# Final scatter reworked so the first `HEAD` chunks go straight from the resident results, plus a shorter hand-over between the second and third phases

A Trainium2 kernel in raw Bass, reviewed for correctness before it was run.

## The reference

~~~python
import numpy as np
import jax
import jax.numpy as jnp
def _softmax(x, axis=-1):
    return jax.nn.softmax(x, axis=axis)
def _gelu(x):
    return jax.nn.gelu(x, approximate=True)
def _silu(x):
    return jax.nn.silu(x)
def _sigmoid(x):
    return jax.nn.sigmoid(x)
def _layernorm(x, axis=-1, eps=1e-05):
    m = jnp.mean(x, axis=axis, keepdims=True)
    v = jnp.var(x, axis=axis, keepdims=True)
    return (x - m) / jnp.sqrt(v + eps)
def _scatter_add(tgt, idx, src, axis=0):
    return tgt.at[idx].add(src)
def _segment_sum(src, seg, n):
    return jax.ops.segment_sum(src, seg, n)
kernel_name = 'mk_gnn_resnorm_d2_gnn_r64_720a10'
def setup_inputs(seed: int=0):
    np.random.seed(seed)
    _w = jnp.asarray
    def _rec_inputs():
        import jax
        import jax.numpy as jnp
        _gk = jax.random.key(seed)
        x = -0.000202 + 1 * jax.random.normal(jax.random.fold_in(_gk, 1), (100000, 64), jnp.float32)
        src = jax.random.randint(jax.random.fold_in(_gk, 2), (25000,), 0, 100000, jnp.int32)
        dst = jnp.minimum((100000 * jax.random.uniform(jax.random.fold_in(_gk, 3), (25000,)) ** 2.0).astype(jnp.int32), 99999)
        _o = jnp.argsort(dst, stable=True)
        src = src[_o]
        dst = dst[_o]
        edge_attr_16 = 0.000196303 + 1.00016 * jax.random.normal(jax.random.fold_in(_gk, 12), (25000, 16), jnp.float32)
        return (x, src, dst, edge_attr_16)
    x, src, dst, edge_attr_16 = _rec_inputs()
    def _L0_gnn_setup():
        import jax, jax.numpy as jnp
        import numpy as np
        N = 100000
        E = 25000
        H = 64
        EF = 16
        EPS = 1e-05
        def _layer_norm(x, gamma, beta):
            mu = jnp.mean(x, axis=-1, keepdims=True)
            var = jnp.mean(jnp.square(x - mu), axis=-1, keepdims=True)
            return (x - mu) * jax.lax.rsqrt(var + EPS) * gamma + beta
        key = jax.random.key(seed)
        ks = jax.random.split(key, 12)
        s = 0.05
        return {'node_features': jax.random.normal(ks[0], (N, H), jnp.float32), 'edge_index': jax.random.randint(ks[1], (2, E), 0, N, dtype=jnp.int64), 'edge_features': jax.random.normal(ks[2], (E, EF), jnp.float32), 'W_m1': jax.random.normal(ks[3], (2 * H + EF, H), jnp.float32) * s, 'b_m1': jnp.zeros((H,), jnp.float32), 'W_m2': jax.random.normal(ks[4], (H, H), jnp.float32) * s, 'b_m2': jnp.zeros((H,), jnp.float32), 'W_u1': jax.random.normal(ks[5], (2 * H, H), jnp.float32) * s, 'b_u1': jnp.zeros((H,), jnp.float32), 'W_u2': jax.random.normal(ks[6], (H, H), jnp.float32) * s, 'b_u2': jnp.zeros((H,), jnp.float32), 'gamma': jnp.ones((H,), jnp.float32), 'beta': jnp.zeros((H,), jnp.float32)}
    _L0_gnn_all = _L0_gnn_setup()
    _L0_gnn_in = {k: v for k, v in _L0_gnn_all.items() if k in ('W_m1', 'b_m1', 'W_m2', 'b_m2', 'W_u1', 'b_u1', 'W_u2', 'b_u2', 'gamma', 'beta')}
    del _L0_gnn_all
    def _L1_gnn_setup():
        import jax, jax.numpy as jnp
        import numpy as np
        N_NODES = 100000
        N_EDGES = 25000
        IN_F, HID_F, OUT_F = (64, 64, 64)
        key = jax.random.key(seed)
        ks = jax.random.split(key, 9)
        return {'x': jax.random.normal(ks[0], (N_NODES, IN_F), dtype=jnp.float32), 'src': jax.random.randint(ks[1], (N_EDGES,), 0, N_NODES, dtype=jnp.int64), 'dst': jax.random.randint(ks[2], (N_EDGES,), 0, N_NODES, dtype=jnp.int64), 'W_self1': jax.random.normal(ks[3], (IN_F, HID_F), dtype=jnp.float32) * (1.0 / np.sqrt(IN_F)), 'W_neigh1': jax.random.normal(ks[4], (IN_F, HID_F), dtype=jnp.float32) * (1.0 / np.sqrt(IN_F)), 'b1': jnp.zeros((HID_F,), dtype=jnp.float32), 'W_self2': jax.random.normal(ks[5], (HID_F, OUT_F), dtype=jnp.float32) * (1.0 / np.sqrt(HID_F)), 'W_neigh2': jax.random.normal(ks[6], (HID_F, OUT_F), dtype=jnp.float32) * (1.0 / np.sqrt(HID_F)), 'b2': jnp.zeros((OUT_F,), dtype=jnp.float32)}
    _L1_gnn_all = _L1_gnn_setup()
    _L1_gnn_in = {k: v for k, v in _L1_gnn_all.items() if k in ('W_self1', 'W_neigh1', 'b1', 'W_self2', 'W_neigh2', 'b2')}
    del _L1_gnn_all
    return {'x': x, 'src': src, 'dst': dst, 'edge_attr_16': edge_attr_16, 'L0_gnn_W_m1': _L0_gnn_in['W_m1'], 'L0_gnn_b_m1': _L0_gnn_in['b_m1'], 'L0_gnn_W_m2': _L0_gnn_in['W_m2'], 'L0_gnn_b_m2': _L0_gnn_in['b_m2'], 'L0_gnn_W_u1': _L0_gnn_in['W_u1'], 'L0_gnn_b_u1': _L0_gnn_in['b_u1'], 'L0_gnn_W_u2': _L0_gnn_in['W_u2'], 'L0_gnn_b_u2': _L0_gnn_in['b_u2'], 'L0_gnn_gamma': _L0_gnn_in['gamma'], 'L0_gnn_beta': _L0_gnn_in['beta'], 'L1_gnn_W_self1': _L1_gnn_in['W_self1'], 'L1_gnn_W_neigh1': _L1_gnn_in['W_neigh1'], 'L1_gnn_b1': _L1_gnn_in['b1'], 'L1_gnn_W_self2': _L1_gnn_in['W_self2'], 'L1_gnn_W_neigh2': _L1_gnn_in['W_neigh2'], 'L1_gnn_b2': _L1_gnn_in['b2']}
def reference(x, src, dst, edge_attr_16, L0_gnn_W_m1, L0_gnn_b_m1, L0_gnn_W_m2, L0_gnn_b_m2, L0_gnn_W_u1, L0_gnn_b_u1, L0_gnn_W_u2, L0_gnn_b_u2, L0_gnn_gamma, L0_gnn_beta, L1_gnn_W_self1, L1_gnn_W_neigh1, L1_gnn_b1, L1_gnn_W_self2, L1_gnn_W_neigh2, L1_gnn_b2):
    import jax
    import jax.numpy as jnp
    def _L0_gnn_ref(node_features, edge_index, edge_features, W_m1, b_m1, W_m2, b_m2, W_u1, b_u1, W_u2, b_u2, gamma, beta):
        import jax, jax.numpy as jnp
        import numpy as np
        N = 100000
        E = 25000
        H = 64
        EF = 16
        EPS = 1e-05
        def _layer_norm(x, gamma, beta):
            mu = jnp.mean(x, axis=-1, keepdims=True)
            var = jnp.mean(jnp.square(x - mu), axis=-1, keepdims=True)
            return (x - mu) * jax.lax.rsqrt(var + EPS) * gamma + beta
        src_idx = edge_index[0]
        dst_idx = edge_index[1]
        h_src = node_features[src_idx]
        h_dst = node_features[dst_idx]
        msg_in = jnp.concatenate([h_dst, h_src, edge_features], axis=1)
        messages = jax.nn.relu(msg_in @ W_m1 + b_m1) @ W_m2 + b_m2
        aggregated = jax.ops.segment_sum(messages, dst_idx, num_segments=node_features.shape[0])
        upd_in = jnp.concatenate([node_features, aggregated], axis=1)
        updated = jax.nn.relu(upd_in @ W_u1 + b_u1) @ W_u2 + b_u2
        return _layer_norm(node_features + updated, gamma, beta)
    def _L1_gnn_ref(x, src, dst, W_self1, W_neigh1, b1, W_self2, W_neigh2, b2):
        import jax, jax.numpy as jnp
        import numpy as np
        N_NODES = 100000
        N_EDGES = 25000
        IN_F, HID_F, OUT_F = (64, 64, 64)
        N = x.shape[0]
        deg = jax.ops.segment_sum(jnp.ones(dst.shape, dtype=x.dtype), dst, num_segments=N)
        inv_deg = jnp.where(deg > 0, 1.0 / jnp.maximum(deg, 1.0), 0.0)[:, None]
        def sage_conv(h, W_s, W_n, b):
            agg = jax.ops.segment_sum(h[src], dst, num_segments=N) * inv_deg
            return h @ W_s + agg @ W_n + b
        h = jax.nn.relu(sage_conv(x, W_self1, W_neigh1, b1))
        return sage_conv(h, W_self2, W_neigh2, b2)
    edge_index = jnp.stack([src, dst])
    x = _layernorm(x + _L0_gnn_ref(x, edge_index, edge_attr_16, L0_gnn_W_m1, L0_gnn_b_m1, L0_gnn_W_m2, L0_gnn_b_m2, L0_gnn_W_u1, L0_gnn_b_u1, L0_gnn_W_u2, L0_gnn_b_u2, L0_gnn_gamma, L0_gnn_beta), axis=-1)
    x = _layernorm(x + _L1_gnn_ref(x, src, dst, L1_gnn_W_self1, L1_gnn_W_neigh1, L1_gnn_b1, L1_gnn_W_self2, L1_gnn_W_neigh2, L1_gnn_b2), axis=-1)
    return x
_drawn_inputs = setup_inputs
def setup_inputs(seed=0):
    import zlib
    import numpy as np
    out = dict(_drawn_inputs(seed))
    spreads = {'L0_gnn_b_m1': (0.0, 2.0),
     'L0_gnn_b_m2': (0.0, 2.0),
     'L0_gnn_b_u1': (0.0, 0.546),
     'L0_gnn_b_u2': (0.0, 0.1),
     'L0_gnn_gamma': (1.0, 0.2),
     'L0_gnn_beta': (0.0, 0.1),
     'L1_gnn_b1': (0.0, 0.1),
     'L1_gnn_b2': (0.0, 0.1)}
    factors = {'edge_attr_16': 8.0, 'L0_gnn_W_m1': 8.0, 'L0_gnn_W_m2': 8.0}
    for name, (base, spread) in spreads.items():
        noise = np.random.default_rng([zlib.crc32(name.encode()), seed]).standard_normal(out[name].shape)
        drawn = base * np.exp(spread * noise) if base else spread * noise
        out[name] = jnp.asarray(drawn.astype(out[name].dtype))
    for name, factor in factors.items():
        out[name] = (out[name] * factor).astype(out[name].dtype)
    return out
~~~

## The kernel before

This version passed the check below.

Parts that the change does not touch are left out, as marked.

~~~python
from contextlib import ExitStack
import concourse.bass as bass
from concourse import mybir
P = 128
H = 64
EPS = 1e-5
BANK = 512
RING = 4
UNROLL = 4
ALU = mybir.AluOpType
ACT = mybir.ActivationFunctionType
F32 = mybir.dt.float32
BF16 = mybir.dt.bfloat16
I32 = mybir.dt.int32
AX_X = mybir.AxisListType.X
class Step:
    def __init__(self, eng, k, base, kept, stride=UNROLL):
        self.eng, self.k, self.base, self.kept, self.stride = eng, k, base, kept, stride
    def back(self, n):
        return Step(self.eng, self.k, self.base - n, self.kept, self.stride)
    def pair(self):
        return [Step(self.eng, self.k, 2 * self.base + i, self.kept, 2 * self.stride) for i in range(2)]
# ... lines 23 to 30 left out
    def done(self, lag=0, each=1, ring=1):
        add = each * ((self.base - lag) // ring + 1)
        if self.k is None:
            return max(add, 0)
        assert add > 0 and self.stride % ring == 0
        key = (each * self.stride // ring, add)
        if key not in self.kept:
            self.kept[key] = self.eng.snap(self.k * key[0] + add)
        return self.kept[key]
    def slot(self, ring):
        return self.base % ring
def all_steps(eng, first, count, body, peel):
    assert (count - peel) % UNROLL == 0
    for i in range(peel):
        body(Step(eng, None, first + i, {}))
    with eng.Fori(0, (count - peel) // UNROLL) as k:
        kept = {}
        for i in range(UNROLL):
            body(Step(eng, k, first + peel + i, kept))
def written_out(eng, first, count, body):
    for i in range(count):
        body(Step(eng, None, first + i, {}))
def within(count):
    def run(stage, c):
        if c.k is not None or 0 <= c.base < count:
            stage(c)
    return run
def build_gnn(nc, x, src, dst, edge_attr, W_m1, b_m1, W_m2, b_m2, W_u1, b_u1, W_u2, b_u2, gamma, beta,
              W_self1, W_neigh1, b_1, W_self2, W_neigh2, b_2, out):
    N = x.shape[0]
    E = src.shape[0]
    EF = edge_attr.shape[1]
    TC = 4
    EC = TC * P
    NCH = -(-E // EC)
    EP = NCH * EC
    NT = EP // P
    TA = NT // 2
    DT, DT3 = 6, 4
    DC, DC3 = DT * P, DT3 * P
    DW = DT * H
    assert NT % 2 == 0 and TA <= P and E % 100 == 0
    NTP = NT + 2 * TC
    Q0 = NCH + 3
    T0 = Q0 + NCH + 3
    NPAIR = (NCH + 1) // 2
    ND = T0 + NPAIR + -(-(N - T0 * DC - NPAIR * DC3) // DC)
    OVER = (ND - NPAIR) * DC + NPAIR * DC3 - N
    assert 0 <= OVER < DC and ND > T0 + NPAIR
    END = ND + 3
    LOOPED3 = 1 + (NPAIR - 4) // UNROLL * UNROLL
    assert END >= T0 + NPAIR and ND % 2 == 1 and (NCH - 1) * EC <= E
    LATE = Q0
    dense, edge = within(ND), within(NCH)
    OP, PIECES, LEFT = 125, 10, 5
    OT, OW = E // OP, E // PIECES
    OWP = LEFT << (OW // LEFT - 1).bit_length()
    assert OP * OT == E and PIECES * OW == E and E % 4 == 0 and E < 1 << 22
    NOWHERE = 1 << 20
    assert N < NOWHERE
    def scratch(name, shape, dt):
        return nc.dram_tensor(name, shape, dt, kind="Internal").ap()
    dst_line = scratch("dst_line", (EP + 2,), I32)
    src_line = scratch("src_line", (EP,), I32)
    ea_rows = scratch("ea_rows", (EP, EF), F32)
    same_line = scratch("same_line", (EP,), F32)
    count_line = scratch("count_line", (EP,), F32)
    inv_line = scratch("inv_line", (EP,), F32)
    row_of_node = scratch("row_of_node", (N, 1), I32)
    x1_rows = scratch("x1_rows", (2 * EP, H), F32)
    h1_rows = scratch("h1_rows", (2 * EP, H), F32)
    with ExitStack() as ctx:
        def sb(name, shape, dt=F32):
            return ctx.enter_context(nc.sbuf_tensor(name, shape, dt))
        def sem(name):
            return ctx.enter_context(nc.semaphore(name))
        def sems(name, n):
            return [sem(f"{name}{i}") for i in range(n)]
        def bank(name):
            return ctx.enter_context(nc.psum_tensor(name, [P, BANK], F32))
# ... lines 111 to 145 left out
        SRC, DSTG, SIDX, ENUM = range(4)
# ... lines 147 to 243 left out
        def width(s):
            return (DT3 if T0 <= s.base < T0 + NPAIR else DT) * H
        def tiles(ap):
            return ap.rearrange("p (t f) -> p t f", f=H)
        def halves(ap):
# ... lines 249 to 256 left out
        def _(sp):
# ... lines 258 to 267 left out
            NP_ = EP - E
# ... lines 269 to 309 left out
            def dense_rows(dram, s):
# ... lines 311 to 317 left out
                return dram[bass.ds(at, rows), :].rearrange("(p t) f -> p (t f)", p=P)
            def edge_rows(dram, c, base):
                return dram[bass.ds(c.value(EC, base), EC), :].rearrange("(t p) f -> p t f", p=P)
            def edge_line(dram, c):
# ... lines 322 to 343 left out
            def store_count(c):
                at = edge_line(count_line, c)
                sp.wait_ge(m_agg_sb, c.done())
                sp.dma_start(at, m_agg[H:H + 1, c.slot(2)]).then_inc(count_stored[c.slot(2)], 16)
            def store_ends(table, rows, done, stored, c):
                at_d, at_s = edge_rows(table, c, 0), edge_rows(table, c, EP)
                v = halves(rows[:, c.slot(2)])
# ... lines 351 to 359 left out
            def phase1(s):
# ... lines 361 to 365 left out
                dense(store_dense, s.back(3))
            all_steps(sp, 0, NCH - UNROLL, phase1, peel=1 + UNROLL)
            written_out(sp, NCH - UNROLL, UNROLL + 1, phase1)
            pair = lambda ap: ap.rearrange("(q n) -> q n", q=TA)
            for q in range(2):
                sp.wait_ge(count_stored[q], 16 * ((NCH + 1 - q) // 2))
            sp.dma_start(counts[:, :], pair(count_line)).then_inc(counts_in, 16)
            written_out(sp, NCH + 1, Q0 - NCH - 1, phase1)
            sp.wait_ge(counts_inv, 1)
            sp.dma_start(pair(inv_line), counts[:, :]).then_inc(inv_stored, 16)
            def load_lines(c, into, agg_done):
                same_at, inv_at = edge_line(same_line, c), edge_line(inv_line, c)
                sp.wait_ge(agg_done, c.done(2))
                sp.sem_inc(lines_cleared, 1)
                sp.dma_start(same[0:H, c.slot(2)], to_all(same_at, H)).then_inc(into[c.slot(2)], 16)
                sp.dma_start(inv[:, c.slot(2)], to_all(inv_at, H)).then_inc(into[c.slot(2)], 16)
# ... lines 382 to 387 left out
            for q in range(2):
                sp.wait_ge(x1_stored[q], 32 * ((NCH + 1 - q) // 2))
            written_out(sp, 0, 3, load_x1)
            sp.wait_ge(inv_stored, 16)
            written_out(sp, 0, 2, q_lines)
            def only_dense(s):
                dense(load_dense, s.back(-2))
                dense(store_dense, s.back(3))
            def phase2(s):
                c = s.back(Q0)
                dense(load_dense, s.back(-2))
                edge(store_h1, c.back(2))
                edge(load_x1, c.back(-3))
                if c.base > 0:
                    edge(q_lines, c.back(-1))
                dense(store_dense, s.back(3))
            all_steps(sp, Q0, NCH - UNROLL, phase2, peel=1 + UNROLL)
            written_out(sp, Q0 + NCH - UNROLL, UNROLL - 1, phase2)
            written_out(sp, NCH - 3, 2, store_h1)
            written_out(sp, Q0 + NCH - 1, 1, only_dense)
            written_out(sp, NCH - 1, 1, store_h1)
            written_out(sp, Q0 + NCH, T0 - Q0 - NCH - 1, only_dense)
            for q in range(2):
                sp.wait_ge(h1_stored[q], 32 * ((NCH + 1 - q) // 2))
            def load_h1(c):
                at = edge_rows(h1_rows, c, 0)
                sp.wait_ge(t_T_ps, c.done(RING))
                sp.dma_start(halves(er[:, c.slot(RING)])[:, :, 1], at).then_inc(t_h1_in[c.slot(RING)], 16)
            def load_t_x1(c):
                at = edge_rows(x1_rows, c, 0)
                sp.wait_ge(t_r_sb, c.done(RING))
                sp.dma_start(tiles(t_x1[:, c.slot(RING)]), at).then_inc(t_h1_in[c.slot(RING)], 16)
            def load_pair(v):
                A, B = v.pair()
                for c in (A, B):
                    edge(load_h1, c)
                for c in (A, B):
                    edge(load_t_x1, c)
            def load_pair_lines(v):
                A, B = v.pair()
                for c in (A, B):
                    edge(t_lines, c)
            load_pair(Step(sp, None, 0, {}))
            load_pair_lines(Step(sp, None, 0, {}))
            written_out(sp, T0 - 1, 1, only_dense)
            def phase3(s):
                load_pair(s.back(T0 - 1))
                load_pair_lines(s.back(T0 - 1))
                dense(load_dense, s.back(-2))
                dense(store_dense, s.back(3))
            all_steps(sp, T0, LOOPED3, phase3, peel=1 + UNROLL)
            written_out(sp, T0 + LOOPED3, END - T0 - LOOPED3, phase3)
        @block.gpsimd
        def _(pool):
# ... lines 442 to 444 left out
            pool.wait_ge(pool_consts, 1)
            nc.gpsimd.affine_select(out=ident[:, :], in_=ident[:, :], compare_op=ALU.not_equal, fill=1.0, base=0,
                                    pattern=[[-1, P]], channel_multiplier=1).then_inc(pool_consts, 1)
            nc.gpsimd.iota(edges[:, ENUM, :], pattern=[[P, NTP]], base=0, channel_multiplier=1).then_inc(pool_consts, 1)
            bound_of = {n: pool.to_reg(n) for n in (N - 1, 2 * EP - 1, EP)}
            def order_edges():
                G = nc.gpsimd
# ... lines 452 to 465 left out
                with pool.Fori(0, PIECES) as j:
                    pool.dma_start(line_raw[:, :], dst[bass.ds(j * OW, OW)].partition_broadcast(OP)).then_inc(own_in, 16)
                    pool.wait_ge(own_in, pool.snap(j * 16 + 16 + 48))
                    pool.sem_inc(pool_cleared, 1)
# ... lines 470 to 498 left out
                with pool.Fori(0, OT) as t:
# ... lines 500 to 504 left out
                    for table, ix, rows in ((col(src_line), 0, s_int[:, 2:3]), (col(dst_line), 1, s_int[:, 3:4]),
                                            (ea_rows, 0, s_ea[:, :])):
                        pool.indirect_dma_start(table, bass.IndirectOffsetOnAxis(s_int[:, ix:ix + 1], 0), rows, None,
                                                bounds_check=bound_of[EP], oob_is_err=False).then_inc(rows_moved, 16)
                    pool.wait_ge(rows_moved, pool.snap(t * 48 + 48))
                    pool.sem_inc(pool_cleared, 1)
            def gather(into, table, index, bound, s):
                pool.indirect_dma_start(into, None, table, bass.IndirectOffsetOnAxis(index, 0),
                                        bounds_check=bound_of[bound], oob_is_err=False).then_inc(s, 16)
            def landed(stored, each, ring, steps=NCH):
                for r in range(ring):
# ... lines 516 to 521 left out
            with pool.Else():
                pool.sem_inc(pool_cleared, 1)
            pool.sem_inc(ordered, 1)
            def phase1(c):
                v, ix, r = halves(er[:, c.slot(RING)]), ix1[:, c.slot(RING)], c.slot(RING)
                pool.wait_ge(ix1_ready, c.done())
                pool.wait_ge(m_T_ps, c.done(RING))
                pool.sem_inc(pool_cleared, 1)
                for t in range(TC):
                    gather(v[:, t, 0], x, ix[:, SRC, t:t + 1], N - 1, er_in[r])
                    gather(v[:, t, 1], x, ix[:, DSTG, t:t + 1], N - 1, er_in[r])
                if c.k is None and c.base == 0:
                    pool.wait_ge(fill_out, 16)
                for t in range(TC):
                    pool.indirect_dma_start(row_of_node, bass.IndirectOffsetOnAxis(ix[:, SIDX, t:t + 1], 0),
                                            ix[:, ENUM, t:t + 1], None, bounds_check=bound_of[N - 1],
                                            oob_is_err=False).then_inc(rows_set[r], 16)
            all_steps(pool, 0, NCH, phase1, peel=1 + UNROLL)
            landed(rows_set, 16 * TC, RING)
            def find_rows(c):
                pool.wait_ge(ix2_ready, c.done())
                pool.wait_ge(rows_found, c.done(RING))
                pool.sem_inc(pool_cleared, 1)
                for t in range(TC):
                    gather(slots[:, c.slot(RING), t:t + 1], row_of_node, ix2[:, c.slot(RING), SRC, t:t + 1], N - 1, slots_in[c.slot(RING)])
            written_out(pool, 0, RING, find_rows)
            landed(x1_stored, 32, 2)
            def phase2(c):
                pool.wait_ge(rowix_ready, c.done())
                pool.wait_ge(q_T_ps, c.done(RING))
                pool.sem_inc(pool_cleared, 1)
                for t in range(TC):
                    gather(halves(er[:, c.slot(RING)])[:, t, 0], x1_rows, rowix[:, c.slot(RING), t:t + 1], 2 * EP - 1,
                           q_er_in[c.slot(RING)])
                edge(find_rows, c.back(-RING))
            all_steps(pool, 0, NCH - UNROLL, phase2, peel=1 + UNROLL)
            written_out(pool, NCH - UNROLL, UNROLL, phase2)
            def gather_h1(c):
                pool.wait_ge(ix_h1_ready, c.done())
                pool.wait_ge(t_T_ps, c.done(RING))
                pool.sem_inc(pool_cleared, 1)
                for t in range(TC):
                    gather(halves(er[:, c.slot(RING)])[:, t, 0], h1_rows, ix_h1[:, c.slot(RING), t:t + 1], 2 * EP - 1,
                           t_er_in[c.slot(RING)])
            landed(h1_stored, 32, 2)
            all_steps(pool, 0, NCH, gather_h1, peel=1 + UNROLL)
            def scatter_out(c):
                pool.wait_ge(rows_staged, c.done())
                pool.sem_inc(pool_cleared, 1)
                for t in range(TC):
                    pool.indirect_dma_start(out, bass.IndirectOffsetOnAxis(ix_out[:, c.slot(RING), t:t + 1], 0),
                                            tiles(t_out[:, c.slot(RING)])[:, t], None, bounds_check=bound_of[N - 1],
                                            oob_is_err=False).then_inc(rows_scattered[c.slot(RING)], 16)
            def dense_landed(c):
                at = c.value(1, 0)
                stored = [pool.value_load(stored_by[0:1, q, bass.ds(at, 1)], min_val=16, max_val=16 * (ND + 1) // 2)
                          for q in range(2)]
                for q in range(2):
                    pool.wait_ge(out_stored[q], stored[q])
                pool.sem_inc(pool_cleared, 1)
            def scatter_next(c):
                if c.base % UNROLL == 1:
                    dense_landed(c.back(1 - UNROLL))
                scatter_out(c)
            pool.wait_ge(stored_by_ready, 1)
            dense_landed(Step(pool, None, 0, {}))
            written_out(pool, 0, 1, scatter_out)
            all_steps(pool, 1, NCH - 1 - UNROLL, scatter_next, peel=UNROLL)
            landed(out_stored, 16, 2, ND)
            written_out(pool, NCH - UNROLL, UNROLL, scatter_out)
            landed(rows_scattered, 16 * TC, RING)
        @block.tensor
        def _(pe):
            mm, tr = nc.tensor.matmul, nc.tensor.transpose
            pe.wait_ge(pool_consts, 2)
            pe.wait_ge(falls_ready, 1)
            tr(psE[0][:, 0:P], falls_lane[:, :], ident[:, :]).then_inc(falls_T, 1)
            pe.wait_ge(rowf_ready, 1)
            for kind in range(3):
                for a in range(2):
                    last = tr([psF[0], psF[1], psG[0]][kind][:, a * TA:(a + 1) * TA], rowf[:, kind, a], ident[0:TA, 0:TA])
            last.then_inc(edgesT, 1)
            pe.wait_ge(weights_in, 16 * 31)
            tr(psM[0][0:H, 0:H + 1], w_m2[:, :], ident[0:H + 1, 0:H + 1]).then_inc(w_m2T_ps, 1)
            pe.wait_ge(w_m2T_sb, 1)
            mm(psM[1][0:H + 1, 0:H], w_m2T[:, :], w_u1n[:, :], start=True, stop=True).then_inc(w_comb_ps, 1)
            pe.wait_ge(w_comb_sb, 1)
            pe.wait_ge(setup_dve, 1)
            pe.wait_ge(edges_ready, 1)
            def transposes(ps, rows, done, cols=BANK):
                for k in range(cols // P):
                    last = tr(ps[:, k * P:(k + 1) * P], rows[:, k * P:(k + 1) * P], ident[:, :])
                last.then_inc(done, 1)
            def add_bias(ps, which, cols=BANK):
                return mm(ps[:, 0:cols], pick[:, :], bias3[:, which, 0:cols], start=True, stop=False, skip_group_check=True)
            def rows_out(ps, pairs, done, cols=BANK):
                for k in range(cols // P):
                    for n, (lhsT, w) in enumerate(pairs):
                        last = mm(ps[:, k * P:(k + 1) * P], lhsT[:, k * P:(k + 1) * P], w, start=False,
                                  stop=(k == cols // P - 1 and n == len(pairs) - 1), skip_group_check=True)
                last.then_inc(done, 1)
# ... lines 623 to 671 left out
            def m_u(c):
                pe.wait_ge(m_agg_sb, c.done())
                ps = psM[c.slot(2)]
                mm(ps[:, :], bd_u1[:, :], m_xT[:, c.slot(2)], start=True, stop=False)
                mm(ps[:, :], w_comb[:, :], m_agg[:, c.slot(2)], start=False, stop=True).then_inc(m_u_ps, 1)
            def n_r(c):
                pe.wait_ge(n_U_sb, c.done())
# ... lines 679 to 683 left out
            def n_sc(c):
                pe.wait_ge(n_sT_sb, c.done())
                add_bias(psM[c.slot(2)], 1)
                rows_out(psM[c.slot(2)], [(n_sT, bd_c[:, :])], n_sc_ps)
            def q_in(c):
                pe.wait_ge(q_er_in[c.slot(RING)], c.done(0, 16 * TC, RING))
                pe.wait_ge(q_x1_in[c.slot(RING)], c.done(0, 16, RING))
                pe.wait_ge(q_T_sb, c.done(2))
                transposes(psM[c.slot(2)], er[:, c.slot(RING)], q_T_ps)
            def q_hidden(c):
                pe.wait_ge(q_T_sb, c.done())
                pe.wait_ge(q_mean_sb, c.done())
# ... lines 696 to 714 left out
            def phase1(s):
# ... lines 716 to 728 left out
                edge(m_hidden, s)
            all_steps(pe, 0, NCH, phase1, peel=1 + UNROLL)
            written_out(pe, NCH, Q0 - NCH, phase1)
            def phase2(s):
                c = s.back(Q0)
                edge(q_hidden, c.back(2))
                dense(f_in, s)
                dense(g_in, s.back(2))
                dense(g_o, s.back(3))
                dense(f_yT, s.back(1))
                edge(q_in, c.back(1))
                dense(f_u, s)
                dense(f_sc, s.back(1))
                dense(g_hp, s.back(2))
                dense(f_r, s)
            def phase3(s):
                A, B = s.back(T0).pair()
                dense(g_o, s.back(3))
                edge(t_in, A)
                edge(t_in, B)
                dense(g_in, s.back(2))
                dense(f_in, s)
                dense(f_u, s)
                dense(g_hp, s.back(2))
                dense(f_yT, s.back(1))
                dense(f_r, s)
                edge(t_o, A)
                dense(f_sc, s.back(1))
                edge(t_o, B)
            all_steps(pe, Q0, NCH - UNROLL, phase2, peel=1 + UNROLL)
            written_out(pe, Q0 + NCH - UNROLL, UNROLL - 1, phase2)
            written_out(pe, NCH - 3, 1, q_hidden)
            written_out(pe, NCH - 2, 1, q_in)
            written_out(pe, NCH - 2, 1, q_hidden)
            written_out(pe, Q0 + NCH - 1, 1, phase3)
            written_out(pe, NCH - 1, 1, q_in)
            written_out(pe, NCH - 1, 1, q_hidden)
            written_out(pe, Q0 + NCH, T0 - Q0 - NCH, phase3)
            all_steps(pe, T0, LOOPED3, phase3, peel=1 + UNROLL)
            written_out(pe, T0 + LOOPED3, END - T0 - LOOPED3, phase3)
        @block.scalar
        def _(act):
            A = nc.scalar.activation
            act.wait_ge(weights_in, 16 * 31)
            act.wait_ge(setup_dve, 1)
            def copy(into, ps, src_sem, done, s):
                act.wait_ge(src_sem, s.done())
                A(into, ps, ACT.Copy).then_inc(done, 1)
            def relu(into, ps, bias, src_sem, done, s):
                act.wait_ge(src_sem, s.done())
                A(into, ps, ACT.Relu, bias=bias).then_inc(done, 1)
            def square(into, of, src_sem, done, s):
                act.wait_ge(src_sem, s.done())
                A(into, of, ACT.Square).then_inc(done, 1)
            def std(into, var, src_sem, done, s):
                act.wait_ge(src_sem, s.done())
# ... lines 785 to 845 left out
            written_out(act, NCH, Q0 - NCH, phase1)
            def q_T_copy(c):
                act.wait_ge(q_h_ps, c.done(1))
                act.wait_ge(q_agg_sb, c.done(1))
                copy(q_T[:, :], psM[c.slot(2)][:, :], q_T_ps, q_T_sb, c)
            def q_relu(c):
                act.wait_ge(h1_stored[c.slot(2)], c.done(2, 32, 2))
                act.wait_ge(q_h_ps, c.done())
                A(q_h[:, c.slot(2)], psE[c.slot(2)][:, :], ACT.Relu).then_inc(q_h_sb, 1)
            def phase2(s):
                c = s.back(Q0)
                dense(g_xT_copy, s.back(2))
                dense(f_xT_copy, s)
                edge(q_relu, c.back(2))
                edge(q_T_copy, c.back(1))
                dense(g_square, s.back(3))
                dense(f_relu, s)
# ... lines 863 to 875 left out
            def phase3(s):
                A, B = s.back(T0).pair()
                edge(t_T_copy, A)
                dense(f_xT_copy, s)
                dense(g_xT_copy, s.back(2))
                edge(t_T_copy, B)
                dense(f_relu, s)
                dense(g_relu, s.back(2))
                dense(g_square, s.back(3))
                dense(f_square1, s)
                dense(f_square2, s.back(1))
                edge(t_square, A)
                dense(f_root1, s)
                dense(g_root, s.back(3))
                edge(t_square, B)
                dense(f_root2, s.back(1))
                edge(t_root, A)
                edge(t_root, B)
            all_steps(act, Q0, NCH - UNROLL, phase2, peel=1 + UNROLL)
            written_out(act, Q0 + NCH - UNROLL, UNROLL - 1, phase2)
            written_out(act, NCH - 3, 1, q_relu)
            written_out(act, NCH - 2, 1, q_T_copy)
            written_out(act, NCH - 2, 1, q_relu)
            written_out(act, Q0 + NCH - 1, 1, phase3)
            written_out(act, NCH - 1, 1, q_T_copy)
            written_out(act, NCH - 1, 1, q_relu)
            written_out(act, Q0 + NCH, T0 - Q0 - NCH, phase3)
            all_steps(act, T0, LOOPED3, phase3, peel=1 + UNROLL)
            written_out(act, T0 + LOOPED3, END - T0 - LOOPED3, phase3)
        @block.vector
        def _(dve):
            V = nc.vector
            local = [0]
            def after(ins):
                local[0] += 1
                ins.then_inc(zeroed, 1)
                dve.wait_ge(zeroed, local[0])
            for w in (bd_c, bd_u1, bd_u2, bd_s1, bd_s2, w_m1e, w_comb, w_n1, pick, falls_lane):
                V.memset(w[:], 0.0)
            V.memset(edges[:, 0:3, :], 0)
            V.memset(rows2[:, :], 0)
            V.memset(eps_c[:, :], EPS)
            V.memset(m_hid[H:H + 1, :], 1.0)
            after(V.memset(cmean[:, :], 0.0))
            V.memset(fill[:, 0:EF], 0).then_inc(pads_ready, 1)
# ... lines 921 to 942 left out
            dve.wait_ge(edgesT, 1)
            for kind, ps in ((SRC, psF[0]), (DSTG, psF[1]), (SIDX, psG[0])):
                last = V.tensor_copy(edges[:, kind, 0:NT], ps[:, 0:NT])
            last.then_inc(edges_ready, 1)
            dve.wait_ge(edges_ready, 1)
            def stage1(c):
                if c.k is not None or c.base >= RING:
                    dve.wait_ge(er_in[c.slot(RING)], c.done(RING, 16 * 2 * TC, RING))
                    dve.wait_ge(rows_set[c.slot(RING)], c.done(RING, 16 * TC, RING))
                V.tensor_copy(ix1[:, c.slot(RING)], edges[:, :, bass.ds(c.value(TC, 0), TC)]).then_inc(ix1_ready, 1)
            stage1(Step(dve, None, 0, {}))
            stage1(Step(dve, None, 1, {}))
# ... lines 955 to 987 left out
            def variance(into, sq, n, sq_sem, done, s):
                dve.wait_ge(sq_sem, s.done())
                V.tensor_reduce(into, tiles(sq), AX_X, ALU.add).then_inc(done, 1)
            def reciprocal(into, of, std_sem, done, s):
                dve.wait_ge(std_sem, s.done())
                V.reciprocal(into, of).then_inc(done, 1)
            def scaled(into, of, rstd, n, rstd_sem, done, s):
                dve.wait_ge(rstd_sem, s.done())
                V.tensor_tensor(tiles(into), tiles(of), per_row(rstd, n), ALU.mult).then_inc(done, 1)
            def turned_sum(into, yT, xT, src_sem, done, s):
                dve.wait_ge(src_sem, s.done())
# ... lines 999 to 1024 left out
            def m_ea(c):
                dve.wait_ge(m_T_ps, c.done())
                dve.wait_ge(m_hid_ps, c.done(1))
                V.tensor_copy(m_eaT[:, :], psE[c.slot(2)][0:TC * EF, 0:P]).then_inc(m_eaT_sb, 1)
            def scan(rows, c, data, done):
                first = c.k is None and c.base == 0
                carry = 0.0 if first else m_agg[0:rows, 1 - c.slot(2), EC - 1:EC]
# ... lines 1032 to 1076 left out
            def stage2(c):
                if c.k is not None or c.base >= RING:
                    dve.wait_ge(slots_in[c.slot(RING)], c.done(RING, 16 * TC, RING))
                V.tensor_copy(ix2[:, c.slot(RING)], edges[:, :, bass.ds(c.value(TC, 0), TC)]).then_inc(ix2_ready, 1)
            def look(c):
                dve.wait_ge(slots_in[c.slot(RING)], c.done(0, 16 * TC, RING))
# ... lines 1083 to 1087 left out
                dve.wait_ge(away_sb, c.done())
                V.tensor_tensor(rows2[:, bass.ds(at, TC)], away[:, :], slots[:, c.slot(RING)], ALU.add).then_inc(rows_found, 1)
            def stage_x1(c):
                dve.wait_ge(rows_found, c.done())
                if c.k is not None or c.base >= RING:
                    dve.wait_ge(q_er_in[c.slot(RING)], c.done(RING, 16 * TC, RING))
                dve.sem_inc(dve_cleared, 1)
                V.tensor_copy(rowix[:, c.slot(RING)], rows2[:, bass.ds(c.value(TC, 0), TC)]).then_inc(rowix_ready, 1)
            def q_scan(c):
                dve.wait_ge(q_T_sb, c.done())
                dve.wait_ge(q_line_in[c.slot(2)], c.done(0, 32, 2))
                dve.wait_ge(q_mean_sb, c.done(2))
                scan(H, c, q_T[0:H, :], q_agg_sb)
            def mean(into, c, agg_sem, done):
                dve.wait_ge(agg_sem, c.done())
                V.tensor_tensor(into, m_agg[0:H, c.slot(2)], inv[:, c.slot(2)], ALU.mult).then_inc(done, 1)
            def q_average(c):
                dve.wait_ge(q_h_ps, c.done(1))
                mean(q_mean[:, :], c, q_agg_sb, q_mean_sb)
            written_out(dve, 0, 3, stage2)
            def between(s):
                phase1(s)
                c = s.back(Q0)
                edge(look, c.back(-3))
                edge(stage_x1, c.back(-2))
                edge(stage2, c.back(-6))
            written_out(dve, NCH, Q0 - NCH, between)
            dve.wait_ge(counts_in, 16)
            V.reciprocal(counts[:, :], counts[:, :]).then_inc(counts_inv, 1)
            def phase2(s):
                c = s.back(Q0)
                dense(f_scale, s.back(1))
                edge(look, c.back(-3))
                edge(stage_x1, c.back(-2))
                dense(f_sum, s.back(1))
                dense(g_sum, s.back(3))
                edge(q_scan, c.back(1))
                edge(q_average, c.back(1))
                dense(f_variance2, s.back(1))
                dense(f_recip2, s.back(1))
                dense(f_x1_rows, s.back(1))
                edge(stage2, c.back(-6))
                dense(g_variance, s.back(3))
                dense(f_variance1, s)
                dense(g_recip, s.back(3))
                dense(f_recip1, s)
                dense(g_scale, s.back(3))
            def ahead(stage, c):
                if c.k is not None or c.base >= RING:
                    edge(stage, c)
            def stage_h1(c):
                if c.k is not None or c.base >= RING:
                    dve.wait_ge(t_er_in[c.slot(RING)], c.done(RING, 16 * TC, RING))
                V.tensor_copy(ix_h1[:, c.slot(RING)], rows2[:, bass.ds(c.value(TC, 0), TC)]).then_inc(ix_h1_ready, 1)
            def stage_out(c):
                dve.wait_ge(t_out_sb, c.done())
                if c.k is not None or c.base >= RING:
                    dve.wait_ge(rows_scattered[c.slot(RING)], c.done(RING, 16 * TC, RING))
                V.tensor_copy(ix_out[:, c.slot(RING)], edges[:, SIDX, bass.ds(c.value(TC, 0), TC)])
                V.tensor_copy(t_out[:, c.slot(RING)], held[:, bass.ds(c.value(TC * H, 0), TC * H)]).then_inc(rows_staged, 1)
            def t_scan(c):
                dve.wait_ge(t_T_ps, c.done())
                dve.wait_ge(t_line_in[c.slot(2)], c.done(0, 32, 2))
                dve.wait_ge(t_mean_sb, c.done(2))
                scan(H, c, psM[c.slot(2)][0:H, :], t_agg_sb)
            def t_average(c):
                dve.wait_ge(t_o_ps, c.done(2))
                mean(t_T[0:H, c.slot(2)], c, t_agg_sb, t_mean_sb)
            def t_sum(c):
                dve.wait_ge(t_out_sb, c.done(2))
                dve.wait_ge(t_h1_in[c.slot(RING)], c.done(0, 32, RING))
                plus(t_r[:, c.slot(2)], psE[c.slot(2)][:, 0:TC * H], t_x1[:, c.slot(RING)], t_o_ps, t_r_sb, c)
            t_variance = lambda c: variance(t_var[:, c.slot(2)], t_sq[:, c.slot(2)], TC, t_sq_sb, t_var_sb, c)
            t_recip = lambda c: reciprocal(t_rstd[:, c.slot(2)], t_std[:, c.slot(2)], t_std_sb, t_rstd_sb, c)
            def t_scale(c):
                at = c.value(TC * H, 0)
                scaled(held[:, bass.ds(at, TC * H)], t_r[:, c.slot(2)], t_rstd[:, c.slot(2)], TC, t_rstd_sb, t_out_sb, c)
            def phase3(s):
                A, B = s.back(T0).pair()
# ... lines 1167 to 1175 left out
                dense(f_variance1, s)
                edge(t_sum, A)
                dense(g_variance, s.back(3))
                edge(t_sum, B)
                dense(f_variance2, s.back(1))
                edge(t_variance, A)
                dense(g_recip, s.back(3))
                dense(f_recip2, s.back(1))
                edge(t_variance, B)
                dense(f_x1_rows, s.back(1))
                edge(t_recip, A)
                edge(t_recip, B)
                dense(f_recip1, s)
                edge(t_scale, A)
                edge(t_scale, B)
                dense(g_scale, s.back(3))
            all_steps(dve, Q0, NCH - 2 * UNROLL, phase2, peel=1 + UNROLL)
            written_out(dve, Q0 + NCH - 2 * UNROLL, 2 * UNROLL - 1, phase2)
            written_out(dve, NCH - 2, 1, q_scan)
            written_out(dve, NCH - 2, 1, q_average)
            written_out(dve, 0, RING, stage_h1)
            written_out(dve, Q0 + NCH - 1, 1, phase3)
            written_out(dve, NCH - 1, 1, q_scan)
            written_out(dve, NCH - 1, 1, q_average)
            written_out(dve, Q0 + NCH, T0 - Q0 - NCH, phase3)
            all_steps(dve, T0, LOOPED3, phase3, peel=1 + UNROLL)
            written_out(dve, 0, RING, stage_out)
            written_out(dve, T0 + LOOPED3, NPAIR - LOOPED3, phase3)
            rest = END - T0 - NPAIR
            for i in range(rest):
                written_out(dve, T0 + NPAIR + i, 1, phase3)
                written_out(dve, RING + 2 * i, 2, stage_out)
            begun = RING + 2 * rest
            all_steps(dve, begun, NCH - begun, stage_out, peel=(NCH - begun) % UNROLL)
_INS = ["x", "src", "dst", "edge_attr_16", "L0_gnn_W_m1", "L0_gnn_b_m1", "L0_gnn_W_m2", "L0_gnn_b_m2", "L0_gnn_W_u1",
        "L0_gnn_b_u1", "L0_gnn_W_u2", "L0_gnn_b_u2", "L0_gnn_gamma", "L0_gnn_beta", "L1_gnn_W_self1",
        "L1_gnn_W_neigh1", "L1_gnn_b1", "L1_gnn_W_self2", "L1_gnn_W_neigh2", "L1_gnn_b2"]
def kernel(**inputs):
    import numpy as np
    import concourse.bacc as bacc
    from concourse import mybir as mb
    from concourse.bass_utils import run_bass_kernel_spmd
    nc = bacc.Bacc("TRN2", target_bir_lowering=False, num_devices=1)
    arrays, args = {}, []
    for name in _INS:
        a = np.ascontiguousarray(inputs[name])
        arrays[f"in_{name}"] = a
        args.append(nc.dram_tensor(f"in_{name}", a.shape, mb.dt.from_np(a.dtype), kind="ExternalInput").ap())
    rows, cols = inputs["x"].shape
    out = nc.dram_tensor("out_rows", (rows, cols), mb.dt.float32, kind="ExternalOutput").ap()
    build_gnn(nc, *args, out)
    r = run_bass_kernel_spmd(nc, [arrays], core_ids=[0])
    return r.results[0]["out_rows"]
~~~

## The change

The change shortens the gap between phase two and phase three by two dense steps (`T0 = Q0 + NCH + 1`) and groups the last edge chunks of phase two together on every engine. It also stops staging every chunk of the final scatter. The first `HEAD` chunks are written out and scattered directly from `held` with indices from `edges`, once `t_out_sb` shows that all chunks are finished. Only the remaining 28 chunks, which run in a loop, pass through the `ix_out` / `t_out` ring that the vector engine fills. This takes copies off the vector engine, and the Pool queue still starts scattering while the dense tail is running.

~~~diff
--- before.py
+++ after.py
@@ -71,17 +71,18 @@
     DW = DT * H
     assert NT % 2 == 0 and TA <= P and E % 100 == 0
     NTP = NT + 2 * TC
     Q0 = NCH + 3
-    T0 = Q0 + NCH + 3
+    T0 = Q0 + NCH + 1
     NPAIR = (NCH + 1) // 2
     ND = T0 + NPAIR + -(-(N - T0 * DC - NPAIR * DC3) // DC)
     OVER = (ND - NPAIR) * DC + NPAIR * DC3 - N
     assert 0 <= OVER < DC and ND > T0 + NPAIR
     END = ND + 3
     LOOPED3 = 1 + (NPAIR - 4) // UNROLL * UNROLL
     assert END >= T0 + NPAIR and ND % 2 == 1 and (NCH - 1) * EC <= E
     LATE = Q0
+    HEAD = NCH - 7 * UNROLL
     dense, edge = within(ND), within(NCH)
     OP, PIECES, LEFT = 125, 10, 5
     OT, OW = E // OP, E // PIECES
     OWP = LEFT << (OW // LEFT - 1).bit_length()
@@ -402,12 +403,10 @@
                     edge(q_lines, c.back(-1))
                 dense(store_dense, s.back(3))
             all_steps(sp, Q0, NCH - UNROLL, phase2, peel=1 + UNROLL)
             written_out(sp, Q0 + NCH - UNROLL, UNROLL - 1, phase2)
-            written_out(sp, NCH - 3, 2, store_h1)
-            written_out(sp, Q0 + NCH - 1, 1, only_dense)
-            written_out(sp, NCH - 1, 1, store_h1)
-            written_out(sp, Q0 + NCH, T0 - Q0 - NCH - 1, only_dense)
+            written_out(sp, NCH - 3, 3, store_h1)
+            written_out(sp, Q0 + NCH - 1, T0 - Q0 - NCH, only_dense)
             for q in range(2):
                 sp.wait_ge(h1_stored[q], 32 * ((NCH + 1 - q) // 2))
             def load_h1(c):
                 at = edge_rows(h1_rows, c, 0)
@@ -564,32 +563,38 @@
                     gather(halves(er[:, c.slot(RING)])[:, t, 0], h1_rows, ix_h1[:, c.slot(RING), t:t + 1], 2 * EP - 1,
                            t_er_in[c.slot(RING)])
             landed(h1_stored, 32, 2)
             all_steps(pool, 0, NCH, gather_h1, peel=1 + UNROLL)
-            def scatter_out(c):
-                pool.wait_ge(rows_staged, c.done())
-                pool.sem_inc(pool_cleared, 1)
-                for t in range(TC):
-                    pool.indirect_dma_start(out, bass.IndirectOffsetOnAxis(ix_out[:, c.slot(RING), t:t + 1], 0),
-                                            tiles(t_out[:, c.slot(RING)])[:, t], None, bounds_check=bound_of[N - 1],
-                                            oob_is_err=False).then_inc(rows_scattered[c.slot(RING)], 16)
+            def scatter(index, rows, c):
+                pool.indirect_dma_start(out, bass.IndirectOffsetOnAxis(index, 0), rows, None, bounds_check=bound_of[N - 1],
+                                        oob_is_err=False).then_inc(rows_scattered[c.slot(RING)], 16)
             def dense_landed(c):
                 at = c.value(1, 0)
                 stored = [pool.value_load(stored_by[0:1, q, bass.ds(at, 1)], min_val=16, max_val=16 * (ND + 1) // 2)
                           for q in range(2)]
                 for q in range(2):
                     pool.wait_ge(out_stored[q], stored[q])
                 pool.sem_inc(pool_cleared, 1)
+            def scatter_held(c):
+                if c.base % UNROLL == 0:
+                    dense_landed(c.back(1 - UNROLL))
+                for t in range(c.base * TC, (c.base + 1) * TC):
+                    scatter(edges[:, SIDX, t:t + 1], held[:, t * H:(t + 1) * H], c)
+            def scatter_staged(c):
+                pool.wait_ge(rows_staged, c.back(HEAD).done())
+                pool.sem_inc(pool_cleared, 1)
+                for t in range(TC):
+                    scatter(ix_out[:, c.slot(RING), t:t + 1], tiles(t_out[:, c.slot(RING)])[:, t], c)
             def scatter_next(c):
-                if c.base % UNROLL == 1:
+                if (c.base - HEAD) % UNROLL == 0:
                     dense_landed(c.back(1 - UNROLL))
-                scatter_out(c)
+                scatter_staged(c)
             pool.wait_ge(stored_by_ready, 1)
-            dense_landed(Step(pool, None, 0, {}))
-            written_out(pool, 0, 1, scatter_out)
-            all_steps(pool, 1, NCH - 1 - UNROLL, scatter_next, peel=UNROLL)
+            pool.wait_ge(t_out_sb, NCH)
+            written_out(pool, 0, HEAD, scatter_held)
+            all_steps(pool, HEAD, NCH - UNROLL - HEAD, scatter_next, peel=UNROLL)
             landed(out_stored, 16, 2, ND)
-            written_out(pool, NCH - UNROLL, UNROLL, scatter_out)
+            written_out(pool, NCH - UNROLL, UNROLL, scatter_staged)
             landed(rows_scattered, 16 * TC, RING)
         @block.tensor
         def _(pe):
             mm, tr = nc.tensor.matmul, nc.tensor.transpose
@@ -757,14 +762,11 @@
                 edge(t_o, B)
             all_steps(pe, Q0, NCH - UNROLL, phase2, peel=1 + UNROLL)
             written_out(pe, Q0 + NCH - UNROLL, UNROLL - 1, phase2)
             written_out(pe, NCH - 3, 1, q_hidden)
-            written_out(pe, NCH - 2, 1, q_in)
-            written_out(pe, NCH - 2, 1, q_hidden)
-            written_out(pe, Q0 + NCH - 1, 1, phase3)
-            written_out(pe, NCH - 1, 1, q_in)
-            written_out(pe, NCH - 1, 1, q_hidden)
-            written_out(pe, Q0 + NCH, T0 - Q0 - NCH, phase3)
+            written_out(pe, NCH - 2, 2, q_in)
+            written_out(pe, NCH - 2, 2, q_hidden)
+            written_out(pe, Q0 + NCH - 1, T0 - Q0 - NCH + 1, phase3)
             all_steps(pe, T0, LOOPED3, phase3, peel=1 + UNROLL)
             written_out(pe, T0 + LOOPED3, END - T0 - LOOPED3, phase3)
         @block.scalar
         def _(act):
@@ -893,14 +895,11 @@
                 edge(t_root, B)
             all_steps(act, Q0, NCH - UNROLL, phase2, peel=1 + UNROLL)
             written_out(act, Q0 + NCH - UNROLL, UNROLL - 1, phase2)
             written_out(act, NCH - 3, 1, q_relu)
-            written_out(act, NCH - 2, 1, q_T_copy)
-            written_out(act, NCH - 2, 1, q_relu)
-            written_out(act, Q0 + NCH - 1, 1, phase3)
-            written_out(act, NCH - 1, 1, q_T_copy)
-            written_out(act, NCH - 1, 1, q_relu)
-            written_out(act, Q0 + NCH, T0 - Q0 - NCH, phase3)
+            written_out(act, NCH - 2, 2, q_T_copy)
+            written_out(act, NCH - 2, 2, q_relu)
+            written_out(act, Q0 + NCH - 1, T0 - Q0 - NCH + 1, phase3)
             all_steps(act, T0, LOOPED3, phase3, peel=1 + UNROLL)
             written_out(act, T0 + LOOPED3, END - T0 - LOOPED3, phase3)
         @block.vector
         def _(dve):
@@ -1139,11 +1138,9 @@
                 if c.k is not None or c.base >= RING:
                     dve.wait_ge(t_er_in[c.slot(RING)], c.done(RING, 16 * TC, RING))
                 V.tensor_copy(ix_h1[:, c.slot(RING)], rows2[:, bass.ds(c.value(TC, 0), TC)]).then_inc(ix_h1_ready, 1)
             def stage_out(c):
-                dve.wait_ge(t_out_sb, c.done())
-                if c.k is not None or c.base >= RING:
-                    dve.wait_ge(rows_scattered[c.slot(RING)], c.done(RING, 16 * TC, RING))
+                dve.wait_ge(rows_scattered[c.slot(RING)], c.done(RING, 16 * TC, RING))
                 V.tensor_copy(ix_out[:, c.slot(RING)], edges[:, SIDX, bass.ds(c.value(TC, 0), TC)])
                 V.tensor_copy(t_out[:, c.slot(RING)], held[:, bass.ds(c.value(TC * H, 0), TC * H)]).then_inc(rows_staged, 1)
             def t_scan(c):
                 dve.wait_ge(t_T_ps, c.done())
@@ -1190,24 +1187,17 @@
                 edge(t_scale, B)
                 dense(g_scale, s.back(3))
             all_steps(dve, Q0, NCH - 2 * UNROLL, phase2, peel=1 + UNROLL)
             written_out(dve, Q0 + NCH - 2 * UNROLL, 2 * UNROLL - 1, phase2)
-            written_out(dve, NCH - 2, 1, q_scan)
-            written_out(dve, NCH - 2, 1, q_average)
+            for i in range(2, 0, -1):
+                written_out(dve, NCH - i, 1, q_scan)
+                written_out(dve, NCH - i, 1, q_average)
             written_out(dve, 0, RING, stage_h1)
-            written_out(dve, Q0 + NCH - 1, 1, phase3)
-            written_out(dve, NCH - 1, 1, q_scan)
-            written_out(dve, NCH - 1, 1, q_average)
-            written_out(dve, Q0 + NCH, T0 - Q0 - NCH, phase3)
+            written_out(dve, Q0 + NCH - 1, T0 - Q0 - NCH + 1, phase3)
             all_steps(dve, T0, LOOPED3, phase3, peel=1 + UNROLL)
             written_out(dve, 0, RING, stage_out)
-            written_out(dve, T0 + LOOPED3, NPAIR - LOOPED3, phase3)
-            rest = END - T0 - NPAIR
-            for i in range(rest):
-                written_out(dve, T0 + NPAIR + i, 1, phase3)
-                written_out(dve, RING + 2 * i, 2, stage_out)
-            begun = RING + 2 * rest
-            all_steps(dve, begun, NCH - begun, stage_out, peel=(NCH - begun) % UNROLL)
+            written_out(dve, T0 + LOOPED3, END - T0 - LOOPED3, phase3)
+            all_steps(dve, HEAD, NCH - HEAD, stage_out, peel=UNROLL)
 _INS = ["x", "src", "dst", "edge_attr_16", "L0_gnn_W_m1", "L0_gnn_b_m1", "L0_gnn_W_m2", "L0_gnn_b_m2", "L0_gnn_W_u1",
         "L0_gnn_b_u1", "L0_gnn_W_u2", "L0_gnn_b_u2", "L0_gnn_gamma", "L0_gnn_beta", "L1_gnn_W_self1",
         "L1_gnn_W_neigh1", "L1_gnn_b1", "L1_gnn_W_self2", "L1_gnn_W_neigh2", "L1_gnn_b2"]
 def kernel(**inputs):
~~~

## The check

The check is the build for the chip, then a run in the instruction-level simulator with its race detector on. The run must end, and the outputs must be finite and agree with the reference within bounds. The ways it can end:

A. it passes
B. a data race: two accesses to the same memory (SBUF, PSUM or DRAM) that nothing orders, a PSUM bank conflict among them
C. a semaphore race: a wait that different increments can meet, or an increment or clear that is not ordered with a wait and can change what the wait sees
D. deadlock or hang: instructions wait on each other for ever, whether the build finds the cycle, the simulator stops, or the run times out
E. NaN or inf turns up in an output or on the way
F. wrong values: finite, but they differ from the reference by more than the check allows
G. a read of memory that was never written or still holds another tile's data, or an access out of bounds
H. the build refuses the kernel: no space, an operand or instruction that the hardware rules do not allow, or a check of the builder such as low-precision accumulation
I. the chip stops the program with an error

## The review, before the run

**Constants.** E = 25000 gives NCH = 49, Q0 = 52, T0 = 102, NPAIR = 25, ND = 139, OVER = 352, END = 142, LOOPED3 = 21 and HEAD = 21. Every visible assertion holds. The new `all_steps` calls leave 20 steps (Pool) and 24 steps (vector) after their peel, both multiples of 4.

**Phase-two tail.** After step 99 the tensor engine runs `q_hidden(46)`, `q_in(47)`, `q_in(48)`, `q_hidden(47)`, `q_hidden(48)`.
- `q_in(48)` reuses `psM[0]` and waits for `q_T_sb` >= 47, which is the copy of chunk 46. This is safe.
- `q_T_copy(48)` needs `q_h_ps` >= 48. `q_hidden(47)` needs only copy 47, mean 47 and relu 45, so there is no cycle.
- `q_relu(48)` needs store 46, and SP issues that store before anything that depends on relu 48. This is safe.
- SP delays `only_dense(100)`, but no engine needs dense load 102 or store 97 to finish the q chain.

**Phase-three start.** Loads and gathers into `er` still follow complete `h1_stored` counts. The `psM` and `psE` readers of phase two are therefore finished.

**Direct scatter.** `pool.wait_ge(t_out_sb, NCH)` covers every `t_scale` write of `held`. The slice `held[:, t * H:(t + 1) * H]` is [128, 64], the shape used before. `dense_landed` looks ahead three chunks and reaches chunk 23 at most in the head. `rows_scattered` still receives 64 per chunk, so the final `landed` totals agree.

**Staged scatter: the least trusted place.** `scatter_staged` waits for `rows_staged` at `c.back(HEAD).done()`: 1 for chunk 21, 2 for chunk 22, up to 28 for chunk 48. That is right only if the first increment comes from `stage_out(21)`.

The vector engine still runs `written_out(dve, 0, RING, stage_out)` after the phase-three loop. With bases 0 to 3, the new wait evaluates to 64 * ((c - 4) // 4 + 1) = 0, so those four calls pass at once. They fill the ring with chunks 0 to 3 and raise `rows_staged` to 4. Later `all_steps(dve, HEAD, NCH - HEAD, stage_out, peel=UNROLL)` adds 28, making 32 increments where Pool expects 28.

The consequences by number:
- Pool's waits for chunks 21 to 24 (1 to 4) are met before `stage_out(21)` starts.
- Chunk 21 uses slot 1. Its DMAs read `ix_out[:, 1]` and `t_out[:, 1]`, while `stage_out(21)` writes the same bytes.
- `stage_out(21)` waits only for `rows_scattered[1]` >= 320, which is chunks 1, 5, 9, 13 and 17. That orders it after the old users of the slot, not against Pool's scatter of chunk 21.
- The out-store waits in `dense_landed(24)` concern dense rows stored long before, so they add no edge to `stage_out(21)`.
- From chunk 25 on, Pool's wait of 5 is met by `stage_out(21)`, so every later read runs one ring turn ahead of its writer.

If Pool wins, it scatters chunk 1 again in place of chunk 21, and the final chunks may never be scattered. If the vector engine wins, the values come out right, but the pair is still unordered. The race detector should report the DMA read against the vector copy.

A secondary effect is that chunk 21's increments of `rows_scattered[1]` are no longer ordered after the vector engine's wait for 320. They could stand in for chunk 17's late ones. The Trainium skill's page "DMA: Bandwidth & Descriptors" warns of this when DMAs in flight share a semaphore. It could surface as a semaphore race, depending on which engine arrives first.

**Deadlock.** The extra increments only release waits early, so nothing hangs.

**Numerics.** Arithmetic is unchanged.

Chances: A 4%, B 68%, C 17%, D 2%, E 1%, F 5%, G 1%, H 1%, I 1%.

Forecast: B

## The result

The version failed with a data race.

~~~text
RaceCondition: Single-core race (core 0)
WRITE(out_rows) without proper synchronization with prior op WRITE(out_rows) that updates rows_scattered1 to 16, but this WRITE only waited on rows_scattered1 >= 0. Both are SDMA packets (numbered per (queue, engine) ring, over the whole run, in the order their producers registered them): prior is packet #1180 on SWDGE queue 0 (qPoolDynamic) engine 0; current is packet #1260 on SWDGE queue 0 (qPoolDynamic) engine 0: same ring (engine 0), but no packet from #1180 up to (not including) #1260 carries DMB or WB, and a bit on the later packet itself orders nothing before it. Remedy: DMB or WB on th [cut]
Prior Instruction I-1952 :  PL DMACopy out=[dt.float32@out_rows_set:[[64, 100000], [1, 64]]] in=[dt.float32@held_set+256:[[12544, 128], [1, 64]], dt.int32@edges_set+412:[[816, 128], [1, 1]], R[Pool_val_99999_1284]] queue=qPoolDynamic mode=Copy oob_is_err=False cce_op=AluOpType.bypass single_packet=False ant_dge_precooked=False  update:S[rows_scattered1]+=16
Current Instruction I-2160 :  PL DMACopy out=[dt.float32@out_rows_set:[[64, 100000], [1, 64]]] in=[dt.float32@t_out_set+256:[[1024, 128], [1, 64]], dt.int32@ix_out_set+4:[[16, 128], [1, 1]], R[Pool_val_99999_1284]] queue=qPoolDynamic mode=Copy oob_is_err=False cce_op=AluOpType.bypass single_packet=False ant_dge_precooked=False  update:S[rows_scattered1]+=16
~~~

## The repair

A later version passed the same check. Against the failing version:

~~~diff
--- before.py
+++ after.py
@@ -571,31 +571,31 @@
                 at = c.value(1, 0)
                 stored = [pool.value_load(stored_by[0:1, q, bass.ds(at, 1)], min_val=16, max_val=16 * (ND + 1) // 2)
                           for q in range(2)]
                 for q in range(2):
                     pool.wait_ge(out_stored[q], stored[q])
                 pool.sem_inc(pool_cleared, 1)
             def scatter_held(c):
                 if c.base % UNROLL == 0:
                     dense_landed(c.back(1 - UNROLL))
+                pool.wait_ge(t_out_sb, c.done())
                 for t in range(c.base * TC, (c.base + 1) * TC):
                     scatter(edges[:, SIDX, t:t + 1], held[:, t * H:(t + 1) * H], c)
             def scatter_staged(c):
                 pool.wait_ge(rows_staged, c.back(HEAD).done())
                 pool.sem_inc(pool_cleared, 1)
                 for t in range(TC):
                     scatter(ix_out[:, c.slot(RING), t:t + 1], tiles(t_out[:, c.slot(RING)])[:, t], c)
             def scatter_next(c):
                 if (c.base - HEAD) % UNROLL == 0:
                     dense_landed(c.back(1 - UNROLL))
                 scatter_staged(c)
             pool.wait_ge(stored_by_ready, 1)
-            pool.wait_ge(t_out_sb, NCH)
             written_out(pool, 0, HEAD, scatter_held)
             all_steps(pool, HEAD, NCH - UNROLL - HEAD, scatter_next, peel=UNROLL)
             landed(out_stored, 16, 2, ND)
             written_out(pool, NCH - UNROLL, UNROLL, scatter_staged)
             landed(rows_scattered, 16 * TC, RING)
         @block.tensor
         def _(pe):
             mm, tr = nc.tensor.matmul, nc.tensor.transpose
             pe.wait_ge(pool_consts, 2)
@@ -1188,19 +1188,18 @@
                 dense(g_scale, s.back(3))
             all_steps(dve, Q0, NCH - 2 * UNROLL, phase2, peel=1 + UNROLL)
             written_out(dve, Q0 + NCH - 2 * UNROLL, 2 * UNROLL - 1, phase2)
             for i in range(2, 0, -1):
                 written_out(dve, NCH - i, 1, q_scan)
                 written_out(dve, NCH - i, 1, q_average)
             written_out(dve, 0, RING, stage_h1)
             written_out(dve, Q0 + NCH - 1, T0 - Q0 - NCH + 1, phase3)
             all_steps(dve, T0, LOOPED3, phase3, peel=1 + UNROLL)
-            written_out(dve, 0, RING, stage_out)
             written_out(dve, T0 + LOOPED3, END - T0 - LOOPED3, phase3)
             all_steps(dve, HEAD, NCH - HEAD, stage_out, peel=UNROLL)
 _INS = ["x", "src", "dst", "edge_attr_16", "L0_gnn_W_m1", "L0_gnn_b_m1", "L0_gnn_W_m2", "L0_gnn_b_m2", "L0_gnn_W_u1",
         "L0_gnn_b_u1", "L0_gnn_W_u2", "L0_gnn_b_u2", "L0_gnn_gamma", "L0_gnn_beta", "L1_gnn_W_self1",
         "L1_gnn_W_neigh1", "L1_gnn_b1", "L1_gnn_W_self2", "L1_gnn_W_neigh2", "L1_gnn_b2"]
 def kernel(**inputs):
     import numpy as np
     import concourse.bacc as bacc
     from concourse import mybir as mb
~~~

## Which parts matter

Each of these was run through the same check:

- only the part of the repair at lines 580 to 580 (from `for t in range(c.base * TC, (c.base + 1) * TC):`) of the failing version: failed with a data race, as before
- only the part of the repair at lines 592 to 592 (from `pool.wait_ge(t_out_sb, NCH)`) of the failing version: failed with a data race, as before
- only the part of the repair at lines 1197 to 1197 (from `written_out(dve, 0, RING, stage_out)`) of the failing version: passed the check

## Why

The fault is an old call left standing under a new meaning of its semaphore. Pool now reads staged rows only from chunk HEAD = 21 on, and `scatter_staged` waits with `pool.wait_ge(rows_staged, c.back(HEAD).done())`: 1 for chunk 21, 2 for chunk 22, 28 for chunk 48. The first increment should therefore come from `stage_out` of chunk 21. The vector program still holds `written_out(dve, 0, RING, stage_out)` in front of `all_steps(dve, HEAD, NCH - HEAD, stage_out, peel=UNROLL)`. It gives 4 + 28 = 32 increments where Pool counts 28.

Those four calls never block. For chunks 0 to 3 the wait is 64 * ((c - 4) // 4 + 1) = 0. They stand after the first 21 phase-three steps from `T0` on, when `t_scale` has covered chunks 0 to 41. `t_out_sb` reaches 49 only in later vector steps, so `rows_staged` is already 4 when Pool passes `pool.wait_ge(t_out_sb, NCH)`. Pool's waits for chunks 21 to 24 then mean nothing, and slot 1 of `ix_out` and `t_out` holds chunk 1.

The message fits in detail.
- The prior write reads `held_set+256` and `edges_set+412`. Here 256 = 4 * 64, and 412 = 2 * 204 + 4, the `SIDX` row at tile 4. That is the first tile of chunk 1, which takes `rows_scattered1` to 16.
- The current write reads `t_out_set+256` and `ix_out_set+4`, which is slot 1, tile 0.
- Packets #1180 and #1260 are 80 apart. Chunks 1 to 20 issue 20 * 4 = 80 scatters, so with one packet per scatter on that ring the current one is chunk 21.
- Had chunk 21 waited for its own staging, it would be behind `rows_scattered[1]` >= 320 (chunks 1, 5, 9, 13 and 17). The tool saw only `rows_scattered1 >= 0`.

So chunk 1's rows were most likely scattered twice with nothing between. That the two writes hit the same rows because stale indices were read is an inference. It agrees with the check accepting the many other scatters to `out` that do not wait for each other.

The same slip leaves further unordered pairs. Pool's reads of `ix_out[:, 1]` and `t_out[:, 1]` are not ordered against `stage_out(21)`. From chunk 25 on, the wait is met one ring turn too early.

The removal of line 1197, `written_out(dve, 0, RING, stage_out)`, is the cure. Alone it passed. The first increment then comes from `stage_out(21)`, Pool's count of 28 matches, and the 320 wait puts chunk 21's scatter behind the earlier users of the slot. This restores the order the waits were written for and does not merely quiet the checker.

The other two edits replace the single `t_out_sb` wait with one for each held chunk. Each alone failed with a data race as before, and line 1197 passed without them. They have nothing to do with this fault. By the code they let the direct scatter start earlier; no timing is shown.

The message is cut, and it names one pair only. Which other pairs the detector would have reported is not settled. Nor is it shown which bytes raced in the two partial runs.

## On a chip

Yes, by the code's semaphore counts (not run on a chip): Pool could read each ring slot a turn early, and the rows of the last four chunks, 45 to 48, might never be scattered, leaving whatever the dense path stored there. The reported pair would probably do little by itself, since both writes carry chunk 1's results. The Trainium skill's page "DMA: Bandwidth & Descriptors" states that a shared queue or engine does not order two DMAs and that the completion semaphore must be waited on.

## The review in hindsight

The review was right, in letter and in cause. The deciding step was counting producers against the new base: "making 32 increments where Pool expects 28", after working out that the four leftover calls wait for 0.

One detail went differently. It expected that "The race detector should report the DMA read against the vector copy", while the tool named two DMA writes to `out`. The review had the needed piece in hand: "If Pool wins, it scatters chunk 1 again in place of chunk 21". It did not follow that to the second write of the same rows, ordered only by a wait of 0.

It also left the winner open, and the code alone does not settle it: after `t_scale` of chunk 48 the vector engine still has the dense steps up to END before `stage_out(21)`, while Pool has its 84 direct scatters before chunk 21.

## What to carry to other kernels

When a change moves the first index a ring serves, recount every call that increments its semaphore, and compare the total and the first producer with the consumer's rebased wait. A surplus of early increments need not hang; it can let each consumer run ahead of its writer. Evaluate wait formulas at the lowest index still called, because a wait that works out to 0 orders nothing. Several DMAs on one queue need to be ordered on the earlier one's completion wherever it writes rows that a later one reads or writes.
